# A change to a kernel

A Trainium2 kernel in raw Bass. Each change is traced through the code before it is run; then its result is given, and at the end why.

## The inputs

From the reference program:

~~~python
kernel_name = 'mk_early_fusion_d1_tok_img768_r4_b605f3'
~~~

The reference program's inputs, by name, type and shape:

~~~text
x: float32 [32, 3, 96, 96]
txt: float32 [32, 128, 192]
L0_tok_ln_gamma: float32 [3840]
L0_tok_ln_beta: float32 [3840]
L0_tok_W: float32 [192, 3840]
L0_tok_b: float32 [192]
L0_attn_w_key: float32 [512, 192]
L0_attn_w_value: float32 [512, 192]
L0_attn_w_query: float32 [512, 192]
L0_attn_w_gate: float32 [8, 192]
L0_attn_w_out: float32 [192, 512]
L0_ffn_norm_w: float32 [192]
L0_ffn_router_w: float32 [8, 192]
L0_ffn_gate_w: float32 [8, 384, 192]
L0_ffn_up_w: float32 [8, 384, 192]
L0_ffn_down_w: float32 [8, 192, 384]
~~~

## The kernel

This version passes the check below. Parts that the changes do not touch are left out, as marked.

~~~python
import itertools
from contextlib import ExitStack
import concourse.bass as bass
from concourse import mybir
ALU = mybir.AluOpType
ACT = mybir.ActivationFunctionType
AX = mybir.AxisListType
F32 = mybir.dt.float32
F32R = mybir.dt.float32r
BF16 = mybir.dt.bfloat16
I32 = mybir.dt.int32
U32 = mybir.dt.uint32
P = 128
B = 32
D = 192
# ... lines 16 to 18 left out
CH = 3
PARTS = 5
PFEAT = 16 * 16 * PARTS * CH
# ... lines 22 to 25 left out
CHUNK = 16
HEAD_S = 3 * CHUNK
CT_TILES = CHUNK // TQ
CHUNKS = -(-SEQ // CHUNK)
NH = 8
DK = 64
SPAD = CHUNKS * CHUNK
NE = 8
DE = 384
FC = DE // P
# ... lines 36 to 39 left out
D2 = D - P
LN_EPS = 1e-5
RMS_EPS = 1e-6
DECAY = 0.95
# ... lines 44 to 62 stand in the diff
TOKENS = B * SEQ
GROUP = 4
LOADS = (0, 1, 2, 4, 8, 12, 16, 20, 24, 28, 32, 36, 40, 41)
XC = D + NE
# ... lines 67 to 76 left out
class Steps:
    def __init__(self, eng, sem):
        self.eng, self.sem, self.base, self.n = eng, sem, 0, 0
    def mark(self, ins):
        self.n += 1
        return ins.then_inc(self.sem, 1)
    def wait(self):
        self.eng.wait_ge(self.sem, self.base + self.n)
    def wait_apart(self):
        self.wait()
        self.eng.nop(nofuse=True)
    def link(self, ins):
        self.mark(ins)
        self.wait()
def build(nc, pixels, bands, text, W, bias, attn_w, par, norm_w, router_w, gu_w, down_w, consts, out):
    with ExitStack() as ctx:
        ctx.enter_context(nc.allow_non_contiguous_dma("small transposed parameters"))
        base0 = nc.sbuf_base + (-nc.sbuf_base) % 64
        top = [base0]
        def at(name, shape, dt, offset):
            return nc.alloc_sbuf_tensor_at(name, shape, dt, offset=offset)
# ... lines 98 to 102 left out
        def sb(name, shape, dt=F32):
# ... lines 104 to 106 left out
            return at(name, shape, dt, room(n))
        def sem(name):
            return ctx.enter_context(nc.semaphore(name))
        r_w = room(NE * 3 * 2 * DE * 4 + NE * FC * 2 * D * 4)
        r_hres = room(TILES * D * 4)
        r_kv = room(2 * 2 * CHUNKS * P * 4)
        r_gh = room(2 * 2 * NH * D * 4)
        imgT = at("imgT", [P, 8, 4, CH, P], F32, r_w)
        band = [at(f"band{i}", [P, CH, 16, 64], F32, r_w + 49152 + 12288 * i) for i in range(2)]
        wraw = at("wraw", [P, WCOLS, D], F32, r_gh)
        aw = at("aw", [P, 3584], F32, r_gh)
# ... lines 118 to 121 left out
        x0 = at("x0", [P, D], F32, r_gh + 14336)
        x0n = at("x0n", [P, D], F32, r_gh + 15104)
        x0T = at("x0T", [DH, 2, SPAD], F32, r_gh + 15872)
        sqjunk = at("sqjunk", [P, CH, 16, 32], BF16, r_gh + 17280 + 1536)
        k0T, v0T = (at(n, [P, 4, SPAD], F32, r_gh + 17280 + 2816 * i) for i, n in enumerate(("k0T", "v0T")))
        r_wd = r_w + NE * 3 * 2 * DE * 4
        wa = at("wa", [P, NE * 3 * 2 * DE], F32R, r_w)
        wa5 = wa[:].rearrange("p (e r w f) -> p e r w f", e=NE, r=3, w=2)
        wd = at("wd", [P, NE * FC * 2 * D], F32R, r_wd)
        wd4 = wd[:].rearrange("p (g h d) -> p g h d", h=2, d=D)
        ring = [at(f"ring{i}", [P, DE], F32, r_gh + 18688 + 1536 * i) for i in range(RING)]
        wcT = at("wcT", [P, 24, 193], F32, r_kv)
# ... lines 134 to 140 stand in the diff
        sm = at("sm", [P, 512], F32, r_gh + 4096)
        arow = [at(f"arow{i}", [P, D], F32, r_gh + 6144 + 768 * i) for i in range(2)]
        crow = [at(f"crow{i}", [P, XC], F32, r_gh + 7680 + 800 * i) for i in range(2)]
        xfd = [at(f"xf{p}", [P, CT_TILES, DROW], F32, r_gh + 9280 + 3136 * p) for p in range(XBUF)]
        r_ffn = r_kv
        xh = [at(f"xh{i}", [P, 2 * P], F32R, r_ffn + 1024 * i) for i in range(2)]
        xl = [at(f"xl{i}", [P, 2 * P], F32R, r_ffn + 2048 + 1024 * i) for i in range(2)]
        sg = [at(f"sg{i}", [P, DE], F32, r_ffn + 4096 + 1536 * i) for i in range(2)]
        hh = [at(f"hh{i}", [P, DE], F32, r_ffn + 7168 + 1536 * i) for i in range(2)]
        hth = [at(f"hth{i}", [P, DE], F32R, r_ffn + 10240 + 1536 * i) for i in range(2)]
        htl = [at(f"htl{i}", [P, DE], F32R, r_ffn + 13312 + 1536 * i) for i in range(2)]
        ysb = [at(f"ysb{i}", [P, D], F32, r_ffn + 16384 + 768 * i) for i in range(2)]
        ylo = [at(f"ylo{i}", [P, D], F32, r_ffn + 17920 + 768 * i) for i in range(2)]
        yall = at("yall", [P, TILES * 2 * D], F32, r_w)
# ... lines 155 to 166 left out
        cst = sb("cst", [P, C_ALL])
        ident = sb("ident", [P, P])
        ltri = sb("ltri", [P, P], BF16)
        onesb = sb("onesb", [P, P], BF16)
        scb = sb("scb", [P, 2, D])
        sumwb, constb = scb[:, 0, :], scb[:, 1, :]
        onesf = sb("onesf", [P, P])
# ... lines 174 to 180 stand in the diff
        rwsc = sb("rwsc", [DH, 2, NE])
        gpick = sb("gpick", [P, CHUNKS, CHUNK])
        gsum = sb("gsum", [P, CHUNKS])
        kgate = sb("kgate", [P, CHUNKS])
# ... lines 185 to 205 left out
        xT = [at("xT0", [DH, 2, 512], F32, r_xT0), at("xT1", [DH, 2, 512], F32, r_gh)]
        tmp = [at(f"tmp{i}", [P, D], F32, r_xT0 + 2048 + 768 * i) for i in range(2)]
        zrow = sb("zrow", [P, DROW])
# ... lines 209 to 218 left out
        bank = [ctx.enter_context(nc.psum_tensor(f"bank{i}", [P, 512], F32)) for i in range(5)]
        pair = ctx.enter_context(nc.psum_tensor("pair", [P, 1024], F32))
        bank += [pair[:, 0:512], pair[:, 512:1024]]
        bank.append(ctx.enter_context(nc.psum_tensor("bank7", [P, 512], F32)))
        pair4 = pair[:].rearrange("p (k w) -> p k w", k=2)[:, :, 0:2 * AC].rearrange("p k (j w) -> p k j w", j=2)
# ... lines 224 to 239 stand in the diff
        s_ptok = sem("patch_tokens")
        s_v0, s_sd0, s_x0n, s_x0t, s_x0T = (sem(n) for n in ("var0", "std0", "x0_norm", "x0T_mm", "x0T_out"))
        s_wqc, s_rw8, s_h1, s_zpad = sem("queries_centred"), sem("router_in"), sem("text_normed"), sem("pads_zeroed")
        s_rsel, s_pick, s_head = sem("selection_ready"), sem("selection_mm"), sem("selection_out")
# ... lines 244 to 268 left out
        y_rows = ydram[0:2 * TOKENS, :].rearrange("(p n k) d -> p n (k d)", n=TILES, k=2)
        out_q = out.rearrange("b (n q) d -> q b n d", q=TQ)
        hres3 = hres.rearrange("p (n d) -> p n d", d=D)
        block = ctx.enter_context(nc.Block())
# ... lines 273 to 279 stand in the diff
            n = (SLOTS - max(ahead) - lo) // 2
            def there(k):
                return "".join(p for p, a in zip(parts, ahead) if 0 <= k + a < SLOTS)
# ... lines 283 to 312 left out
                eng.wait_ge(s_fin, t + n)
                for q in (2 * side, 2 * side + 1):
                    eng.dma_start(out_q[q][:, t:t + n, :], hres3[32 * q:32 * q + 32, t:t + n, :]).then_inc(s_out[side], 16)
# ... lines 316 to 334 stand in the diff
                sp.dma_start(band[i][:], bands[:, 2 + i]).then_inc(s_band[2 + i], 16)
            sp.wait_ge(s_sq, 30)
            sp.wait_ge(s_pat, PTILES)
            sp.dma_start(wd4[:, :, 1, :].bitcast(F32), down_w).then_inc(s_rawd, 16)
            for e in range(NE):
                sp.dma_start(wa5[:, e, 1].bitcast(F32), gu_w[0:P, e]).then_inc(s_rawm[e], 16)
            sp.wait_ge(s_kv, 4 * NH)
            for r in range(2 * NE):
                if r >= RING:
                    sp.wait_ge(s_lo, DOWN_UNITS + 3 * ((r - RING) // 2) + (r - RING) % 2 + 2)
                for half in range(2):
                    sp.dma_start(ring[r % RING][64 * half:64 * half + 64, :], gu_w[P:D, r // 2, r % 2]).then_inc(s_rawr[r % RING], 16)
            sp.dma_start(disp[NE * REGION:NE * REGION + P, :], zrow[:]).then_inc(s_zf, 16)
            sp.wait_ge(s_cnt, 1)
            for e in range(NE):
                n = sp.value_load(cti[0:1, 1, e:e + 1], min_val=0, max_val=TILES * P)
                sp.dma_start(disp[bass.ds(n + e * REGION, P), :], zrow[:]).then_inc(s_zf, 16)
            sp.wait_ge(s_zf, 16 * (NE + 1))
            sp.wait_ge(s_tab, 1)
            for p in range(XBUF):
                for j in range(4):
                    n = len([c for c in range(p, CHUNKS, XBUF) if 4 * c + j < TILES])
                    sp.wait_ge(s_scat[p][j], 32 * n)
            def load_slot(s, b, first=False):
                if not first:
                    sp.wait_ge(s_xst, s - 1)
                    sp.wait_ge(s_dest, s - 1)
                row = sp.value_load(tab[0:1, 0, bass.ds(s, 1)], min_val=0, max_val=NE * REGION)
                sp.dma_start(xs[b][:, 0:D], disp[bass.ds(row, P), 0:D]).then_inc(s_xs[b], 16)
                sp.dma_start(xs[b][:, D:2 * P + 3], disp[bass.ds(row, P), D1:DROW]).then_inc(s_xs[b], 16)
            load_slot(0, 0, True)
            load_slot(1, 1, True)
            with sp.Fori(0, SLOTS // 2 - 1) as i:
# ... lines 368 to 371 left out
            for b in range(2):
                sp.wait_ge(s_ys[b], 16 * ((SLOTS + 1 - b) // 2))
            for g in range(0, len(LOADS) - 1, 2):
                load_results(sp, g)
            store_results(sp, 0)
            for side in range(2):
                sp.wait_ge(s_out[side], 16 * 2 * -(-TILES // GROUP))
# ... lines 379 to 385 stand in the diff
            act.dma_start(nw8[:], norm_w.partition_broadcast(NE)).then_inc(s_rw8, 16)
            square_n = itertools.count(1)
            def square(out, src, k):
# ... lines 389 to 399 left out
                square(sqjunk[:, :, 0:8, 0:16], band[(i + 1) % 2][:, :, 0:8, 16 * j + 8:16 * j + 24], 12 * j + 3 * i + 3)
            def projection(n):
                act.wait_ge(s_k0, n + 1)
# ... lines 403 to 410 stand in the diff
                nc.scalar.activation(of_group(std1, g), of_group(mvt[:, :, 1], g), ACT.Sqrt,
                                     bias=cst[:, C_EPS:C_EPS + 1]).then_inc(s_sd1, 1)
            def add_norm(g):
                act.wait_ge(s_r1, g + 1)
                for t in LN_GROUPS[g]:
                    nc.scalar.activation(hres3[:, t, :], hres3[:, t, :], ACT.Identity, scale=a1[:, t:t + 1],
                                         bias=b1[:, t:t + 1]).then_inc(s_h1, 1)
            for p in range(9):
# ... lines 419 to 426 left out
                if p == 4:
                    act.wait_ge(s_v0, 1)
                    nc.scalar.activation(sx[:, 0:1], mv0[:, 1:2], ACT.Sqrt, bias=cst[:, C_EPS:C_EPS + 1]).then_inc(s_sd0, 1)
# ... lines 430 to 433 left out
            def keys(h):
                act.wait_ge(s_kv, h + 1)
                nc.scalar.copy(keysT[:, :, 3:CHUNKS, CHUNK * seat(h):CHUNK * seat(h) + CHUNK],
                               bank[4 + h % 4][0:DH, 0:2 * (SPAD - HEAD_S)].rearrange("p (m c s) -> p m c s", m=2, s=CHUNK)
# ... lines 438 to 441 left out
            nc.scalar.preload_act_table_set("sigmoid_and_others")
# ... lines 443 to 450 left out
            nc.scalar.preload_act_table_set("sqrt_and_others")
# ... lines 452 to 464 left out
            def rows(c):
# ... lines 466 to 468 left out
                nc.scalar.activation(crow[c % 2][:], bank[7][:, D:D + XC], ACT.Copy,
                                     scale=kgate[:, c:c + 1]).then_inc(s_rows, 1)
# ... lines 471 to 475 left out
            def std2(c):
                act.wait_ge(s_v2, c + 1)
                v = mv2[:, 0:nt(c), 1]
                nc.scalar.activation(sq[:, 0, 0:nt(c)], v, ACT.Sqrt, bias=cst[:, C_EPS:C_EPS + 1])
                nc.scalar.activation(sq[:, 1, 0:nt(c)], v, ACT.Sqrt, scale=1.0 + RMS_EPS,
                                     bias=cst[:, C_EPS + 1:C_EPS + 2]).then_inc(s_sd2, 1)
            def norm2(c):
# ... lines 483 to 487 left out
                nc.scalar.copy(xfd[x][:, 0:n, D + 1:DROW],
                               cst[:, C_DEST + 4 * c:C_DEST + 4 * c + n].unsqueeze(2).to_broadcast([P, n, 2]))
                nc.scalar.copy(xfd[x][:, 0:n, D], idxf[:, 8 * c:8 * c + 2 * n].rearrange("p (j k) -> p j k", k=2)[:, :, 0])
                for j in range(n):
                    nc.scalar.activation(xfd[c % XBUF][:, j, 0:D], hres3[:, 4 * c + j, :], ACT.Identity,
                                         scale=rs[:, c, 1, j:j + 1], bias=bb[:, c, 1, j:j + 1]).then_inc(s_xf, 1)
            def add_norm2(c):
                for j in range(nt(c)):
                    t = hres3[:, 4 * c + j, :]
                    nc.scalar.activation(t, t, ACT.Identity, scale=a2[:, c, j:j + 1],
                                         bias=bb[:, c, 0, j:j + 1]).then_inc(s_upd, 1)
            def high(n):
                if unit(n) is None:
                    if n == 0:
                        act.wait_ge(s_rawd, 16)
                    g = slice(6 * n, 6 * n + 6)
                    ins = nc.scalar.copy(wd4[:, g, 0, :], wd4[:, g, 1, :].bitcast(F32))
                else:
                    e, k = unit(n)
                    if k == 0:
                        act.wait_ge(s_rawm[e], 16)
                        ins = nc.scalar.activation(wa5[:, e, 0], wa5[:, e, 1].bitcast(F32), ACT.Copy, scale=nwab[:, 0:1])
                    else:
                        r = 2 * e + k - 1
                        act.wait_ge(s_rawr[r % RING], 32 * (r // RING + 1))
                        ins = nc.scalar.activation(wa5[:, e, 2, k - 1], ring[r % RING][:], ACT.Copy, scale=nwab[:, 1:2])
                ins.then_inc(s_hi, 1)
            act.wait_ge(s_kgr, 1)
            rows(0)
            rows(1)
            for c in range(CHUNKS):
# ... lines 519 to 530 left out
                if c + 2 < CHUNKS:
                    rows(c + 2)
# ... lines 533 to 541 left out
            nc.scalar.preload_act_table_set("silu_and_others")
            def step(k, b, parts="xsht"):
# ... lines 544 to 546 left out
                if "s" in parts:
                    act.wait_ge(s_gu, k + 2)
                    nc.scalar.activation(sg[1 - b][:], bank[2 * (1 - b)][:, 0:DE], ACT.Silu).then_inc(s_sg, 1)
                if "h" in parts:
                    act.wait_ge(s_ht, k + 1)
                    nc.scalar.copy(hth[b][:], bank[4][:, 0:DE]).then_inc(s_hth, 1)
# ... lines 553 to 565 left out
        def _(pool):
            pool.memset(onesf[:], 1.0).then_inc(s_pool, 1)
            pool.memset(ident[:], 0.0).then_inc(s_pool, 1)
# ... lines 569 to 571 left out
            pool.affine_select(out=ident[:], in_=ident[:], compare_op=ALU.not_equal, fill=1.0, base=0,
                               pattern=[[-1, P]], channel_multiplier=1)
            pool.affine_select(out=ltri[:], in_=ltri[:], compare_op=ALU.is_gt, fill=0.0, base=0,
                               pattern=[[1, P]], channel_multiplier=-1).then_inc(s_cons, 1)
# ... lines 576 to 593 left out
            with pool.Fori(0, SLOTS // 2) as i:
                for b in range(2):
                    store(2 * i + b, b)
            if SLOTS % 2:
# ... lines 598 to 630 stand in the diff
            ins.then_inc(s_spread, 1)
            def project(dst, w, hp, a, b):
                for m in range(2):
                    ins = pe.matmul(dst, w[:, m, P * hp:P * hp + P], x0T[:, m, a:b], start=(m == 0), stop=(m == 1))
# ... lines 635 to 650 left out
            def head_kv(which, hp):
                for m in range(2):
                    for o in range(2):
                        ins = pe.matmul(bank[4 + 2 * which + o][0:DH, 192 * m:192 * m + 192].rearrange(
                                            "p (c f) -> p c f", c=3)[:, :, CHUNK * hp:CHUNK * hp + CHUNK],
# ... lines 656 to 659 left out
            def turn(c, half):
                tiles = range(4 * c + 2 * half, 4 * c + min(nt(c), 2 * half + 2))
                pe.wait_ge(s_h1, 1 + max(NORMED.index(t) for t in tiles))
                if c or half:
                    pe.wait_ge(s_xT, 2 * c + half)
                for jj, t in enumerate(tiles):
                    for m in range(2):
# ... lines 667 to 673 stand in the diff
                ins = pe.transpose(bank[2][0:DH, P * m:P * m + P], x0n[:, DH * m:DH * m + DH], ident[:])
            ins.then_inc(s_x0t, 1)
            patch(7)
            pe.wait_ge(s_attw, 16)
# ... lines 678 to 683 left out
            patch(8)
# ... lines 685 to 690 left out
            def pick(tiles):
                a, n = tiles[0], len(tiles)
                pe.matmul(x0sel[:, :, a:a + n, :], onesf[:, 0:DH], selr[:, 1, a:a + n].unsqueeze(1).to_broadcast([P, 2, n, TQ]),
# ... lines 694 to 724 left out
            def rows(c):
                if c:
                    pe.wait_ge(s_rows, 2 * c)
                for k in range(4):
                    pe.transpose(bank[7][:, DH * k:DH * k + DH], (keysT, valsT)[k // 2][:, k % 2, c, :], ident[0:DH, 0:DH])
# ... lines 730 to 762 left out
            rows(0)
            scores(0)
            rows(1)
            pe.wait_ge(s_st0, 1)
            for c in range(CHUNKS):
# ... lines 768 to 795 left out
                if c + 2 < CHUNKS:
                    rows(c + 2)
# ... lines 798 to 811 left out
            def step(k, b, parts="xght"):
                if "x" in parts:
# ... lines 814 to 816 left out
                    for m in range(2):
                        ins = pe.transpose(bank[5][:, P * m:P * m + P], xs[b][:, P * m:P * m + P], ident[:])
                    ins.then_inc(s_xst, 1)
                if "g" in parts:
# ... lines 821 to 823 left out
                    for which in range(2):
                        high, low, rest = (wa[:, bass.ds(e * (6 * DE) + 2 * DE * r + DE * which, DE)] for r in range(3))
                        acc = bank[2 * o + which][:, 0:DE]
# ... lines 827 to 832 left out
                if "h" in parts:
# ... lines 834 to 836 left out
                    for c in range(FC):
                        ins = pe.transpose(bank[4][:, P * c:P * c + P], hh[b][:, P * c:P * c + P], ident[:])
# ... lines 839 to 853 left out
                    if not isinstance(k, int) or k + 3 < TAB:
                        pe.reg_load(gate_reg[1 - b], tab[0:1, 1, bass.ds(k + 3, 1)])
            pipeline(pe, step, "xght", (2, 1, 0, -1))
# ... lines 857 to 887 stand in the diff
            st.link(v.tensor_scalar(rwm[:], rwm[:], 1.0 / D, None, ALU.mult))
            v.tensor_scalar(rw8[:], rw8[:], rwm[:], None, ALU.subtract).then_inc(s_router, 1)
            st.mark(v.memset(eb[:], 0.0))
            st.link(v.memset(smask[:], 1.0))
            st.mark(v.memset(smask[:, :, 0:1], 0.0))
            st.mark(v.memset(top8[:], 0.0))
            st.mark(v.memset(rs[:], 1.0))
            st.mark(v.memset(mv0[:], 1.0))
            st.mark(v.memset(mvt[:, 3:5, :], 1.0))
            for i in range(2):
                st.mark(v.memset(nst[i][:], 0.0))
            st.mark(v.memset(ecs[:], 0.0))
            v.memset(x0T[:], 0.0).then_inc(s_zpad, 1)
            st.wait()
            v.wait_ge(s_spread, 2)
            st.mark(v.tensor_copy(scb[:].rearrange("p k d -> p (k d)"), bank[4][:, 0:2 * D]))
            router = bank[7][0:DH, 0:2 * NE].rearrange("p (m e) -> p m e", m=2)
# ... lines 905 to 910 stand in the diff
                i, j = p // 3, p % 3
                acc = bank[PATCH_BANK[p % 4]]
                v.wait_ge(s_sq, 4 * min(p + 1, 3) + 3 * max(0, p - 2))
                st.link(v.tensor_reduce(var, sc[:, j, 3 * i + 1:3 * i + 5], AX.X, ALU.add))
                st.link(v.tensor_scalar(var, var, 1.0 / PFEAT, LN_EPS, ALU.mult, ALU.add))
                v.wait_ge(s_pat, p + 1)
                st.link(v.tensor_scalar(mean, acc[:, D:D + 1], -1.0 / PFEAT, None, ALU.mult))
                st.link(v.tensor_tensor(q, mean, mean, ALU.mult))
                v.tensor_tensor(sd2[:, 16 + p:17 + p], var, q, ALU.subtract).then_inc(s_pv, 1)
                t = tmp[p % 2]
                v.scalar_tensor_tensor(out=t[:], in0=sumwb, scalar=mean, in1=acc[:, 0:D],
                                       op0=ALU.mult, op1=ALU.add).then_inc(s_patout, 1)
            def patch_norm(p):
# ... lines 924 to 928 left out
                for q4 in range(4):
                    tt = GRID * (3 * (q4 // 2) + i) + 3 * (q4 % 2) + j
                    a, o = 32 * q4, 32 * (tt % TQ)
                    ins = v.scalar_tensor_tensor(out=hres3[o:o + 32, tt // TQ, :], in0=t[a:a + 32, :],
                                                 scalar=inv[a:a + 32, :], in1=constb[a:a + 32, :],
                                                 op0=ALU.mult, op1=ALU.add)
                ins.then_inc(s_ptok, 1)
            def bn1(tiles, at):
                for t in tiles:
                    st.mark(v.bn_stats(stats[:, t - at, :], hres3[:, t, :]))
                st.wait_apart()
                for t in tiles:
                    ins = v.bn_aggr(mvt[:, t, :], stats[:, t - at, :])
# ... lines 942 to 946 left out
            def scale1(g):
                v.wait_ge(s_sd1, g + 1)
                std, inv, den, a, b, decayed, tok = (of_group(x, g) for x in (
                    std1, rstd1, den1, a1, b1, aD, cst[:, C_TOK:C_TOK + TILES]))
                st.wait()
                st.link(v.reciprocal(inv, std))
                ins = v.scalar_tensor_tensor(out=b, in0=of_group(mvt[:, :, 0], g), scalar=-1.0, in1=inv, op0=ALU.mult, op1=ALU.mult)
                if g < 4:
                    st.mark(ins)
                else:
                    st.link(ins)
                    shape = [P, 7, TQ] if g == 4 else [P, 2, 2, TQ]
                    sel = cst[:, C_SEL:C_SEL + TQ].unsqueeze(1)
                    if g == 5:
                        sel = sel.unsqueeze(1)
                    st.mark(v.tensor_tensor(of_group(selr[:, 0], g), sel.to_broadcast(shape),
                                            inv.unsqueeze(g - 2).to_broadcast(shape), ALU.mult))
                    v.tensor_tensor(of_group(selr[:, 1], g), sel.to_broadcast(shape),
                                    b.unsqueeze(g - 2).to_broadcast(shape), ALU.mult).then_inc(s_rsel, 1)
                v.tensor_scalar(a, inv, 1.0, None, ALU.add).then_inc(s_r1, 1)
                st.link(v.tensor_scalar(den, std, 1.0, None, ALU.add))
                st.link(v.reciprocal(den, den))
                st.mark(v.tensor_tensor(decayed, den, tok, ALU.mult))
            for p in range(9):
                if p > 5:
                    patch_norm(p - 1)
                if p == 8:
                    v.wait_ge(s_ptok, 8)
                    st.mark(v.bn_stats(stats[:, 7, :], hres3[:, 7, :]))
# ... lines 976 to 982 left out
                if p == 4:
                    v.wait_ge(s_x0, 16 * 4)
                    st.mark(v.bn_stats(stats2[:, 0, :], x0[:]))
# ... lines 986 to 988 left out
                    st.link(v.tensor_reduce(wqm[:], wq, AX.X, ALU.add))
                    st.link(v.tensor_scalar(wqm[:], wqm[:], 1.0 / D, None, ALU.mult))
                    v.tensor_tensor(wq, wq, wqm[:].unsqueeze(2).to_broadcast([P, 4, D]), ALU.subtract).then_inc(s_wqc, 1)
                if p == 5:
# ... lines 993 to 995 left out
                    v.tensor_scalar(x0n[:], x0[:], mv0[:, 0:1], sx[:, 2:3], ALU.subtract, ALU.mult).then_inc(s_x0n, 1)
# ... lines 997 to 1007 left out
            for t in (3, 4, 8):
                st.mark(v.bn_stats(stats[:, t, :], hres3[:, t, :]))
# ... lines 1010 to 1014 left out
            def vals(h):
                v.wait_ge(s_kv, NH + h + 1)
                v.tensor_copy(valsT[:, :, 3:CHUNKS, CHUNK * seat(h):CHUNK * seat(h) + CHUNK],
                              bank[4 + h % 4][0:DH, 0:2 * (SPAD - HEAD_S)].rearrange("p (m c s) -> p m c s", m=2, s=CHUNK)
# ... lines 1019 to 1028 left out
            st.link(v.tensor_tensor(gpick[:], bank[3][:, 0:SPAD].rearrange("p (c s) -> p c s", s=CHUNK),
                                    cst[:, C_PICK:C_PICK + CHUNK].unsqueeze(1).to_broadcast([P, CHUNKS, CHUNK]), ALU.mult))
            v.tensor_reduce(gsum[:], gpick[:], AX.X, ALU.add).then_inc(s_gs, 1)
# ... lines 1032 to 1034 left out
            v.tensor_tensor(kgate[:], kgate[:], cst[:, C_KEY:C_KEY + CHUNKS], ALU.mult).then_inc(s_kgr, 1)
# ... lines 1036 to 1041 left out
            st.wait()
            def mask(c):
                w = P * nt(c)
                v.wait_ge(s_sc, c + 1)
                v.tensor_tensor(sm[:, 0:w].rearrange("p (t b) -> p t b", b=B),
                                bank[0][:, 0:w].rearrange("p (t b) -> p t b", b=B),
                                cst[:, C_MASK:C_MASK + TQ * nt(c)].unsqueeze(2).to_broadcast([P, TQ * nt(c), B]),
                                ALU.mult).then_inc(s_sm, 1)
            def residual(c):
                for j in range(nt(c)):
# ... lines 1052 to 1054 left out
                    v.scalar_tensor_tensor(out=hres3[:, n, :], in0=pair4[:, j // 2, j % 2, 0:D], scalar=aD[:, n:n + 1],
                                           in1=hres3[:, n, :], op0=ALU.mult, op1=ALU.add).then_inc(s_h2, 1)
            def sums(c):
                a, b = -(-nt(c) // 2), min(2, nt(c))
                zz = z[:, 0:nt(c), :].rearrange("p (k j) e -> p k j e", k=a)
                st.link(v.tensor_tensor(zz, pair4[:, 0:a, 0:b, D:XC],
                                        aD[:, 4 * c:4 * c + nt(c)].rearrange("p (k j) -> p k j", k=a).unsqueeze(3)
                                        .to_broadcast([P, a, b, NE]), ALU.mult))
                v.tensor_tensor(zz, pair4[:, 0:a, 0:b, XC:AC], zz, ALU.add).then_inc(s_z, 1)
            def stats_2(c):
                v.wait_ge(s_h2, 4 * c + nt(c))
                for j in range(nt(c)):
                    st.mark(v.bn_stats(stats2[:, j, :], hres3[:, 4 * c + j, :]))
# ... lines 1068 to 1071 left out
            def picks(c):
                n = nt(c)
                v.wait_ge(s_z, c + 1)
                if c:
                    st.mark(v.tensor_copy(eb[:, :, 0], ecs[:, :, 4]))
                v.nop(nofuse=True)
                t8 = top8[:, 32 * c:32 * c + 8 * n].rearrange("p (j e) -> p j e", e=8)
                for j in range(n):
                    st.mark(v.max(t8[:, j, :], z[:, j, :]))
                st.wait_apart()
                for j in range(n):
                    st.mark(v.max_index(i8[:, j, :], t8[:, j, :], z[:, j, :]))
                st.wait()
# ... lines 1085 to 1087 left out
                st.link(v.tensor_tensor(ohv.rearrange("p (a e) -> p a e", e=NE),
                                        cst[:, C_EXP:C_EXP + NE].unsqueeze(1).to_broadcast([P, 2 * n, NE]),
                                        fi.unsqueeze(2).to_broadcast([P, 2 * n, NE]), ALU.is_equal))
                o4 = ohv.rearrange("p (j k e) -> p j k e", k=2, e=NE)
                st.link(v.tensor_tensor(eb[:, :, 1:1 + n].rearrange("p e j -> p j e"), o4[:, :, 0, :], o4[:, :, 1, :], ALU.add))
                v.tensor_tensor_scan(ecs[:].rearrange("p e j -> p (e j)"), smask[:].rearrange("p e j -> p (e j)"),
                                     eb[:].rearrange("p e j -> p (e j)"), 0.0, ALU.mult, ALU.add).then_inc(s_e, 1)
                v.wait_ge(s_e, c + 1)
            def places(c):
# ... lines 1097 to 1100 left out
                st.link(v.tensor_tensor(ohm[:, 0:16 * n].rearrange("p (j k e) -> p j k e", k=2, e=NE),
                                        oh[:, 0:16 * n].rearrange("p (j k e) -> p j k e", k=2, e=NE),
                                        bank[6][:, RK:RK + NE * n].rearrange("p (e j) -> p j e", e=NE).unsqueeze(2)
                                        .to_broadcast([P, n, 2, NE]), ALU.mult))
                st.link(v.tensor_reduce(rk, ohm[:, 0:16 * n].rearrange("p (a e) -> p a e", e=NE), AX.X, ALU.add))
# ... lines 1106 to 1108 left out
                v.scalar_tensor_tensor(out=posu[x][:, 0:2 * n], in0=fi, scalar=float(REGION), in1=rk,
                                       op0=ALU.mult, op1=ALU.add).then_inc(s_pos, 1)
            def scale2(c):
# ... lines 1112 to 1114 left out
                st.mark(v.tensor_scalar(a2[:, c, 0:n], rs[:, c, 0, 0:n], 1.0, None, ALU.add))
                v.scalar_tensor_tensor(out=bb[:, c, :, 0:n], in0=mv2[:, 0:n, 0].unsqueeze(1).to_broadcast([P, 2, n]),
                                       scalar=-1.0, in1=rs[:, c, :, 0:n], op0=ALU.mult, op1=ALU.mult).then_inc(s_s2, 1)
                v.wait_ge(s_s2, c + 1)
            def low(n):
# ... lines 1120 to 1123 left out
                else:
                    e, k = unit(n)
                    if k == 0:
                        raw = wa5[:, e, 1]
                        ins = v.scalar_tensor_tensor(out=raw, in0=raw.bitcast(F32), scalar=nwab[:, 0:1],
                                                     in1=wa5[:, e, 0].bitcast(F32), op0=ALU.mult, op1=ALU.subtract)
                    else:
                        both = wa5[64:P, e, 2, k - 1, :]
                        ins = v.scalar_tensor_tensor(out=both, in0=ring[(2 * e + k - 1) % RING][64:P, :], scalar=nwab[64:P, 1:2],
                                                     in1=both.bitcast(F32), op0=ALU.mult, op1=ALU.subtract)
# ... lines 1134 to 1150 left out
            st.mark(v.memset(one, 1.0))
            st.mark(v.tensor_scalar(cnt, bank[6][:, RK + 64:RK + 64 + NE], float(P - 1), None, ALU.add))
            v.tensor_copy(cti[:, 1, :], bank[6][:, RK + 64:RK + 64 + NE]).then_inc(s_cnt, 1)
            st.wait()
# ... lines 1155 to 1157 left out
            st.link(v.tensor_tensor_scan(cum, one, til, 0.0, ALU.mult, ALU.add))
            st.link(v.tensor_tensor(fst, cum, til, ALU.subtract))
            sl = cst[:, C_SLOT:C_SLOT + TAB]
            past = tabf[:]
            st.link(v.tensor_tensor(past, sl.unsqueeze(2).to_broadcast([P, TAB, NE]),
                                    cum.unsqueeze(1).to_broadcast([P, TAB, NE]), ALU.is_ge))
            st.link(v.tensor_reduce(slotf[:, 0, :], past, AX.X, ALU.add))
            st.link(v.tensor_tensor(past, past, til.unsqueeze(1).to_broadcast([P, TAB, NE]), ALU.mult))
            st.link(v.tensor_reduce(slotf[:, 1, :], past, AX.X, ALU.add))
            st.link(v.tensor_tensor(slotf[:, 1, :], sl, slotf[:, 1, :], ALU.subtract))
            st.link(v.tensor_scalar(slotf[:, 2, :], slotf[:, 0, :], float(REGION // P), None, ALU.mult))
            st.link(v.tensor_tensor(slotf[:, 1, :], slotf[:, 1, :], slotf[:, 2, :], ALU.add))
            st.link(v.tensor_scalar(slotf[:, 1, :], slotf[:, 1, :], float(P), float(NE * REGION), ALU.mult, ALU.min))
            st.link(v.tensor_scalar(slotf[:, 0, :], slotf[:, 0, :], float(NE - 1), None, ALU.min))
            st.mark(v.tensor_copy(tab[:, 0, :], slotf[:, 1, :]))
            v.tensor_copy(tab[:, 1, :], slotf[:, 0, :]).then_inc(s_tab, 1)
            st.wait()
            t4 = top8[:].rearrange("p (c j e) -> p c j e", j=4, e=8)
            t3 = top8[:, 0:8 * TILES].rearrange("p (n e) -> p n e", e=8)
            st.link(v.tensor_tensor(t4, t4, rs[:, :, 1, :].unsqueeze(3).to_broadcast([P, CHUNKS, 4, 8]), ALU.mult))
            st.link(v.tensor_copy(esum[:], t3[:, :, 0]))
            v.tensor_tensor(t3, t3, esum[:].unsqueeze(2).to_broadcast([P, TILES, 8]), ALU.subtract).then_inc(s_w, 1)
            v.wait_ge(s_exp, 1)
            st.link(v.tensor_reduce(esum[:], t3, AX.X, ALU.add))
            st.link(v.reciprocal(esum[:], esum[:]))
            st.link(v.tensor_tensor(wts[:].rearrange("p (n k) -> p n k", k=2), t3[:, :, 0:2],
                                    esum[:].unsqueeze(2).to_broadcast([P, TILES, 2]), ALU.mult))
            def step(k, b, parts="xght"):
                if "x" in parts:
                    v.wait_ge(s_xst, k + 3)
                    v.scalar_tensor_tensor(out=dest[:, bass.ds(k + 2, 1)], in0=xs[b][:, 2 * P:2 * P + 1],
                                           scalar=slotf[:, 0, bass.ds(k + 2, 1)],
                                           in1=xs[b][:, 2 * P + 1 + b:2 * P + 2 + b],
                                           op0=ALU.not_equal, op1=ALU.add).then_inc(s_dest, 1)
                    v.wait_ge(s_xh, k + 3)
                    v.tensor_tensor(xl[b][:], bank[5][:, 0:2 * P], xh[b][:].bitcast(F32), ALU.subtract).then_inc(s_xlo, 1)
                if "g" in parts:
                    o = 1 - b
                    v.wait_ge(s_sg, k + 2)
                    v.tensor_tensor(hh[o][:], sg[o][:], bank[2 * o + 1][:, 0:DE], ALU.mult).then_inc(s_hh, 1)
                if "h" in parts:
                    v.wait_ge(s_hth, k + 1)
                    v.tensor_tensor(htl[b][:], bank[4][:, 0:DE], hth[b][:].bitcast(F32), ALU.subtract).then_inc(s_htl, 1)
                if "t" in parts:
# ... lines 1202 to 1205 left out
                    v.tensor_tensor(ysb[o][:], bank[6 + o][:, 0:D], ylo[o][:], ALU.add).then_inc(s_y, 1)
            pipeline(v, step, "xght", (2, 1, 0, -1), peel=2)
            v.wait_ge(s_upd, TILES)
            for n in range(TILES):
                if n % 2 == 0:
                    pair = range(n, min(n + 2, TILES))
                    for a in pair:
                        if a in LOADS:
                            v.wait_ge(s_yg[LOADS.index(a)], 16)
                    for k in range(2):
                        for a in pair:
                            t, y = hres[:, D * a:D * (a + 1)], yall[:, 2 * D * a + D * k:2 * D * a + D * k + D]
                            ins = v.scalar_tensor_tensor(out=t, in0=y, scalar=wts[:, 2 * a + k:2 * a + k + 1], in1=t,
                                                         op0=ALU.mult, op1=ALU.add)
                            if k:
                                ins.then_inc(s_fin, 1)
                            else:
                                st.mark(ins)
                        st.wait()
_INS = ['x', 'txt', 'L0_tok_ln_gamma', 'L0_tok_ln_beta', 'L0_tok_W', 'L0_tok_b', 'L0_attn_w_key', 'L0_attn_w_value',
        'L0_attn_w_query', 'L0_attn_w_gate', 'L0_attn_w_out', 'L0_ffn_norm_w', 'L0_ffn_router_w', 'L0_ffn_gate_w',
        'L0_ffn_up_w', 'L0_ffn_down_w']
def shape_constants():
    import numpy as np
    c = np.zeros((P, C_ALL), np.float64)
    p = np.arange(P)
    step = p % CHUNK
    for k in range(CHUNKS):
        c[:, C_KEY + k] = WRITE * DECAY ** (-1.0 - (CHUNK * k + step))
# ... lines 1235 to 1245 stand in the diff
    c[:, C_PAD] = 2 * (TOKENS + p)
# ... lines 1247 to 1253 stand in the diff
def lay_out(inputs):
    import numpy as np
    x, txt = inputs["x"], inputs["txt"]
    quads = np.zeros((TQ, B, CH, 64, 64), np.float32)
# ... lines 1258 to 1261 left out
    quads = quads.reshape(P, CH, 64, 64)
    def pieces(f):
        g = f.reshape(-1, 16, 16, PARTS * CH)
        cols = []
        for dr in range(-1, 3):
            y = 8 * ((dr + 1) % 2)
            for s in range(2):
                part = (1 if s == 0 else 3) if dr <= 0 else (4 if s == 0 else 2)
                for c in range(CH):
                    cols.append(g[:, y:y + 8, :, CH * part + c])
            if dr in (0, 1):
                for c in range(CH):
                    cols.append(np.roll(g[:, 8 * dr:8 * dr + 8, :, c], 8, axis=2))
        return np.ascontiguousarray(np.stack(cols).transpose(3, 2, 0, 1).reshape(P, WCOLS, -1))
    heads = np.zeros((P, 3584), np.float32)
    for k, name in enumerate(("L0_attn_w_key", "L0_attn_w_value")):
        heads[:DH, 1024 * k:1024 * k + 1024] = inputs[name].T.reshape(2, DH, 512).transpose(1, 0, 2).reshape(DH, 1024)
    for k, w in enumerate((inputs["L0_attn_w_query"], inputs["L0_attn_w_out"].T)):
        heads[:, 2048 + 768 * k:2816 + 768 * k] = w.reshape(4, P, D).transpose(1, 0, 2).reshape(P, 768)
# ... lines 1281 to 1290 stand in the diff
        "text": txt.reshape(B, TILES - PTILES, TQ, D).transpose(2, 0, 1, 3).reshape(P, TILES - PTILES, D),
        "patch_w": pieces(inputs["L0_tok_W"]),
        "patch_b": inputs["L0_tok_b"][None],
        "attn_w": heads,
        "params": small,
        "norm_w": inputs["L0_ffn_norm_w"],
        "router_w": inputs["L0_ffn_router_w"],
        "gate_up_w": np.stack([inputs["L0_ffn_gate_w"], inputs["L0_ffn_up_w"]]).transpose(3, 1, 0, 2),
        "down_w": inputs["L0_ffn_down_w"].reshape(NE, D, FC, P).transpose(3, 0, 2, 1).reshape(P, NE * FC, D),
        "consts": shape_constants(),
    }
def kernel(**inputs):
    import numpy as np
# ... lines 1304 to 1307 left out
    laid = lay_out({name: np.asarray(inputs[name]) for name in _INS})
    for name in laid:
        a = np.ascontiguousarray(laid[name])
# ... lines 1311 to 1316 left out
~~~

## The check

Each version is built for the chip and then run in the instruction-level simulator with its race detector on. The run must end, and the outputs must be finite and agree with the reference within bounds. A version can fail by a data race, a semaphore race, a deadlock, NaN or inf, wrong values, a read of memory that it has not written, or a refusal by the build. The simulator fills memory that was never written with NaN and refuses most reads of bytes that still belong to an earlier tile.

## Change 1, to the kernel above

~~~diff
--- before.py
+++ after.py
@@ -44,19 +44,19 @@
 WRITE = 0.1
 C_KEY, C_TOK = 0, CHUNKS
 C_MASK = C_TOK + TILES
-C_STAT = C_MASK + CHUNK
-C_EXP = C_STAT + 24
+C_EXP = C_MASK + CHUNK
 C_SLOT = C_EXP + NE
 C_DEST = C_SLOT + TAB
 C_PAD = C_DEST + TILES
 C_EPS = C_PAD + 2
 C_SEL = C_EPS + 2
 C_PICK = C_SEL + TQ
-C_ONE = C_PICK + CHUNK
-C_ALL = C_ONE + 2
+C_ALL = C_PICK + CHUNK
 WCOLS = 30
+WPIECE = (0, 6, 15, 24, 30)
 Q_GATE, Q_NORM, Q_GB = 0, 2 * P, 2 * P + 2
-Q_ALL = Q_GB + 2 * WCOLS
+Q_STAT = Q_GB + 2 * WCOLS
+Q_ALL = Q_STAT + 24
 EARLY = (0, 1, 2, 5, 6)
 LATE = (3, 4, 7, 8)
 DROW = D + 3
@@ -134,7 +134,8 @@
         rw8 = at("rw8", [NE, D], F32, r_kv + 18560)
         nw8 = at("nw8", [NE, D], F32, r_kv + 19328)
         biasr = at("biasr", [1, D], F32, r_kv + 20096)
-        rowsb = at("rowsb", [2, 2, D], F32, r_kv + 20864)
+        red = at("red", [P, 2, D], F32, r_kv + 20864)
+        prod = at("prod", [P, WCOLS, D], F32, r_w + NE * 3 * 2 * DE * 4)
         keysT = at("keysT", [DH, 2, CHUNKS, P], F32, r_kv)
         valsT = at("valsT", [DH, 2, CHUNKS, P], F32, r_kv + 2 * CHUNKS * P * 4)
         hres = at("hres", [P, TILES * D], F32, r_hres)
@@ -174,7 +175,7 @@
         qpar = sb("qpar", [P, Q_ALL])
         wgR = qpar[0:DH, Q_GATE:Q_NORM].rearrange("p (m f) -> p m f", m=2)
         nwab = qpar[:, Q_NORM:Q_GB]
-        gb = qpar[:, Q_GB:Q_ALL].rearrange("p (c k) -> p c k", k=2)
+        gb = qpar[:, Q_GB:Q_STAT].rearrange("p (c k) -> p c k", k=2)
         selr = sb("selr", [P, 2, PTILES + 3, TQ])
         wqm = sb("wqm", [P, 4])
         rwm = sb("rwm", [NE, 1])
@@ -224,16 +225,17 @@
         RK = 2 * AC
         s_attw, s_cst, s_par, s_bias, s_txt, s_x0 = (sem(n) for n in (
             "attn_weights_in", "consts_in", "params_in", "bias_in", "text_in", "batch0_in"))
-        s_wraw = [sem(f"patch_weights_in{i}") for i in range(2)]
-        s_img = [sem(f"pixels_in{i}") for i in range(4)]
+        s_wraw = [sem(f"patch_weights_in{i}") for i in range(4)]
+        s_img = [sem(f"pixels_in{i}") for i in range(6)]
         s_band = [sem(f"band_in{i}") for i in range(4)]
         s_rawd, s_rawm = sem("raw_down_in"), [sem(f"raw_main_in{e}") for e in range(NE)]
         s_rawr = [sem(f"raw_rest_in{i}") for i in range(RING)]
         s_pool = sem("pool_steps")
         s_dve, s_act = sem("dve_steps"), sem("act_steps")
         s_cons = sem("pool_constants")
-        s_wprep, s_row, s_rowm, s_spread, s_rowout = (sem(n) for n in (
-            "patch_weights_ready", "row_mm", "rows_masked", "row_spread", "row_out"))
+        s_wprep, s_prod, s_red, s_spread = (sem(n) for n in (
+            "patch_weights_ready", "beta_products", "rows_reduced", "row_spread"))
+        s_zrow = sem("zeros_ready")
         s_router = sem("router_centred")
         s_sq = sem("squares")
         s_pat, s_patout, s_pv, s_psd = sem("patch_mm"), sem("patch_read"), sem("patch_var"), sem("patch_std")
@@ -273,7 +275,7 @@
         def seat(h):
             return NH // 2 * (h % 2) + h // 2
         def wcol(dr):
-            return 6 * (dr + 1) + (0, 0, 3, 6)[dr + 1]
+            return WPIECE[dr + 1]
         def pipeline(eng, step, parts, ahead, peel=0):
             first, last = -max(ahead), SLOTS - 1 - min(ahead)
             lo = -min(ahead) + (-min(ahead)) % 2 + peel
@@ -316,19 +318,29 @@
         head_bank = (bank[0][:, 0:4 * HEAD_S], bank[2][:, P:P + 4 * HEAD_S])
         @block.sync
         def _(sp):
-            for i in range(2):
-                sp.dma_start(wraw[:, 15 * i:15 * i + 15, :], W[:, 15 * i:15 * i + 15, :]).then_inc(s_wraw[i], 16)
-            for i in range(2):
-                sp.dma_start(imgT[:, 2 * i:2 * i + 2], pixels[:, 2 * i:2 * i + 2]).then_inc(s_img[i], 16)
+            def weights_in(i):
+                a, b = WPIECE[i], WPIECE[i + 1]
+                sp.dma_start(wraw[:, a:b, :], W[:, a:b, :]).then_inc(s_wraw[i], 16)
+            def pixels_in(i, rows, cols):
+                sp.dma_start(imgT[:, rows, cols], pixels[:, rows, cols]).then_inc(s_img[i], 16)
+            sp.dma_start(qpar[:], par).then_inc(s_par, 16)
+            weights_in(0)
+            weights_in(1)
+            pixels_in(0, slice(0, 2), slice(0, 2))
+            weights_in(2)
+            pixels_in(1, slice(2, 4), slice(0, 2))
+            weights_in(3)
+            pixels_in(2, slice(0, 4), 2)
             for i in range(2):
                 sp.dma_start(band[i][:], bands[:, i]).then_inc(s_band[i], 16)
-            sp.dma_start(imgT[:, 4:6], pixels[:, 4:6]).then_inc(s_img[2], 16)
+            pixels_in(3, slice(0, 4), 3)
+            pixels_in(4, slice(4, 6), slice(0, 4))
             sp.dma_start(hres3[:, PTILES:TILES, :], text).then_inc(s_txt, 16)
-            sp.wait_ge(s_wprep, 1)
-            sp.wait_ge(s_row, 1)
+            sp.wait_ge(s_wprep, 4)
+            sp.wait_ge(s_prod, WCOLS)
             for q in range(TQ):
                 sp.dma_start(x0[32 * q:32 * q + 32, :], text[32 * q]).then_inc(s_x0, 16)
-            sp.dma_start(imgT[:, 6:8], pixels[:, 6:8]).then_inc(s_img[3], 16)
+            pixels_in(5, slice(6, 8), slice(0, 4))
             sp.dma_start(aw[:], attn_w).then_inc(s_attw, 16)
             for i in range(2):
                 sp.wait_ge(s_sq, 12 + 9 * i)
@@ -379,7 +391,6 @@
         @block.scalar
         def _(act):
             steps = Steps(act, s_act)
-            act.dma_start(qpar[:], par).then_inc(s_par, 16)
             act.dma_start(cst[:], consts).then_inc(s_cst, 16)
             act.dma_start(biasr[:], bias).then_inc(s_bias, 16)
             act.dma_start(rw8[:], router_w).then_inc(s_rw8, 16)
@@ -403,8 +414,14 @@
                 to = (k0T, v0T)[n // 2]
                 nc.scalar.copy(to[:, 2 * (n % 2):2 * (n % 2) + 2, HEAD_S:SPAD],
                                bank[PROJ_BANK[n]][:, 0:2 * (SPAD - HEAD_S)].rearrange("p (k s) -> p k s", k=2)).then_inc(s_k0out, 1)
-            act.wait_ge(s_wprep, 1)
-            act.wait_ge(s_row, 1)
+            nc.scalar.preload_act_table_set("sqrt_and_others")
+            act.wait_ge(s_par, 16)
+            for k in range(WCOLS):
+                if k in WPIECE:
+                    act.wait_ge(s_wraw[WPIECE.index(k)], 16)
+                nc.scalar.activation(prod[:, k, :], wraw[:, k, :], ACT.Copy, scale=gb[:, k, 1:2]).then_inc(s_prod, 1)
+            act.wait_ge(s_prod, WCOLS)
+            act.wait_ge(s_wprep, 4)
             squares(0)
             def std_text(g):
                 act.wait_ge(s_v1, g + 1)
@@ -598,33 +615,27 @@
                 store(SLOTS - 1, 0)
         @block.tensor
         def _(pe):
-            pe.wait_ge(s_par, 16)
-            for k in range(WCOLS):
-                if k % 15 == 0:
-                    pe.wait_ge(s_wraw[k // 15], 16)
-                pe.matmul(bank[4][0:2, 0:D], gb[:, k, :], wraw[:, k, :], start=(k == 0), stop=False)
-            pe.wait_ge(s_cst, 16)
-            pe.wait_ge(s_bias, 16)
-            pe.matmul(bank[4][0:2, 0:D], cst[0:1, C_ONE:C_ONE + 2], biasr[:], start=False, stop=True).then_inc(s_row, 1)
             def patch(p):
                 i, j = p // 3, p % 3
-                if p == 0:
-                    pe.wait_ge(s_wprep, 1)
-                    pe.wait_ge(s_img[0], 16)
-                if j == 0:
-                    pe.wait_ge(s_img[i + 1], 16)
+                if p:
+                    pe.wait_ge(s_img[1 + j if i == 0 else 3 + i], 16)
                 if p >= 4:
                     pe.wait_ge(s_patout, p - 3)
                 for k in range(24):
                     dr, s, c = k // 6, k // 3 % 2, k % 3
+                    if p == 0 and k % 6 == 0:
+                        pe.wait_ge(s_wprep, dr + 1)
+                        if k % 12 == 0:
+                            pe.wait_ge(s_img[k // 12], 16)
                     ins = pe.matmul(bank[PATCH_BANK[p % 4]][:, 0:193], imgT[:, 2 * i + dr, j + s, c, :], wcT[:, k, :],
                                     start=(k == 0), stop=(k == 23))
                 ins.then_inc(s_pat, 1)
             patch(0)
-            pe.wait_ge(s_rowm, 1)
-            pe.matmul(bank[4][:, 0:2 * D], onesf[0:2, :], rowsb[:].rearrange("p k d -> p (k d)"), start=True, stop=True
+            patch(1)
+            pe.wait_ge(s_red, 2)
+            pe.wait_ge(s_cons, 1)
+            pe.matmul(bank[4][:, 0:2 * D], onesf[:], red[:].rearrange("p k d -> p (k d)"), start=True, stop=True
                       ).then_inc(s_spread, 1)
-            pe.wait_ge(s_cons, 1)
             pe.wait_ge(s_router, 1)
             for m in range(2):
                 ins = pe.transpose(bank[7][0:DH, NE * m:NE * m + NE], rw8[:, DH * m:DH * m + DH], ident[0:NE, 0:NE])
@@ -667,7 +678,7 @@
                         ins = pe.transpose(bank[1][0:DH, 256 * m + P * jj:256 * m + P * jj + P],
                                            hres3[:, t, DH * m:DH * m + DH], ident[:])
                 ins.then_inc(s_t, 1)
-            for p in range(1, 7):
+            for p in range(2, 7):
                 patch(p)
             pe.wait_ge(s_x0n, 1)
             for m in range(2):
@@ -857,31 +868,33 @@
         @block.vector
         def _(v):
             st = Steps(v, s_dve)
-            v.wait_ge(s_cst, 16)
-            st.mark(v.tensor_copy(wcT[:, :, D:D + 1], cst[:, C_STAT:C_STAT + 24].unsqueeze(2)))
             v.wait_ge(s_par, 16)
+            st.mark(v.tensor_copy(wcT[:, :, D:D + 1], qpar[:, Q_STAT:Q_ALL].unsqueeze(2)))
             for dr in range(-1, 3):
-                if dr in (-1, 1):
-                    v.wait_ge(s_wraw[(dr + 1) // 2], 16)
+                v.wait_ge(s_wraw[dr + 1], 16)
                 k, w = 6 * (dr + 1), wcol(dr)
-                st.mark(v.tensor_tensor(wcT[:, k:k + 6, 0:D], wraw[:, w:w + 6, :],
-                                        gb[:, w:w + 6, 0].unsqueeze(2).to_broadcast([P, 6, D]), ALU.mult))
+                ins = v.tensor_tensor(wcT[:, k:k + 6, 0:D], wraw[:, w:w + 6, :],
+                                      gb[:, w:w + 6, 0].unsqueeze(2).to_broadcast([P, 6, D]), ALU.mult)
                 if dr in (0, 1):
-                    st.wait()
+                    st.link(ins)
                     for s in range(2):
                         a = 64 * (1 - s)
                         for c in range(CH):
                             dst = wcT[a:a + 64, k + 3 * s + c, 0:D]
-                            st.mark(v.scalar_tensor_tensor(out=dst, in0=wraw[a:a + 64, w + 6 + c, :],
-                                                           scalar=gb[a:a + 64, w + 6 + c, 0:1], in1=dst,
-                                                           op0=ALU.mult, op1=ALU.add))
-            st.wait()
-            v.memset(zrow[:], 0.0).then_inc(s_wprep, 1)
-            v.wait_ge(s_wprep, 1)
-            v.wait_ge(s_cons, 1)
-            v.wait_ge(s_row, 1)
-            v.tensor_tensor(rowsb[:], bank[4][0:2, 0:D].unsqueeze(1).to_broadcast([2, 2, D]),
-                            ident[0:2, 0:2].unsqueeze(2).to_broadcast([2, 2, D]), ALU.mult).then_inc(s_rowm, 1)
+                            ins = v.scalar_tensor_tensor(out=dst, in0=wraw[a:a + 64, w + 6 + c, :],
+                                                         scalar=gb[a:a + 64, w + 6 + c, 0:1], in1=dst,
+                                                         op0=ALU.mult, op1=ALU.add)
+                            if s == 0 or c < CH - 1:
+                                st.mark(ins)
+                    st.wait()
+                ins.then_inc(s_wprep, 1)
+            v.wait_ge(s_wprep, 4)
+            v.tensor_reduce(red[:, 0, :], wcT[:, :, 0:D].rearrange("p k d -> p d k"), AX.X, ALU.add).then_inc(s_red, 1)
+            v.wait_ge(s_prod, WCOLS)
+            st.link(v.tensor_reduce(red[:, 1, :], prod[:].rearrange("p k d -> p d k"), AX.X, ALU.add))
+            v.wait_ge(s_bias, 16)
+            v.tensor_tensor(red[0:1, 1, :], red[0:1, 1, :], biasr[:], ALU.add).then_inc(s_red, 1)
+            v.memset(zrow[:], 0.0).then_inc(s_zrow, 1)
             v.wait_ge(s_rw8, 32)
             st.link(v.tensor_tensor(rw8[:], rw8[:], nw8[:], ALU.mult))
             st.link(v.tensor_reduce(rwm[:], rw8[:], AX.X, ALU.add))
@@ -905,6 +918,8 @@
             for i in range(2):
                 st.mark(v.tensor_copy(nst[i][:, :, XC:AC], router))
             v.tensor_copy(rwsc[:], router).then_inc(s_ns, 1)
+            v.wait_ge(s_zrow, 1)
+            v.wait_ge(s_cst, 16)
             st.link(v.tensor_copy(zrow[:, D + 1:DROW], cst[:, C_PAD:C_PAD + 2]))
             mean, var, q = (sd2[:, 25 + k:26 + k] for k in range(3))
             def patch_out(p):
@@ -1235,11 +1250,6 @@
     for n in range(TILES):
         c[:, C_TOK + n] = DECAY ** (TQ * n + p // B)
     c[:, C_MASK:C_MASK + CHUNK] = step[:, None] < np.arange(CHUNK)[None]
-    right = p >= 64
-    for k in range(24):
-        dr, s = k // 6 - 1, k // 3 % 2
-        inner = (right if s == 0 else ~right) if dr in (0, 1) else np.zeros(P, bool)
-        c[:, C_STAT + k] = 1.0 + inner
     c[:, C_EXP:C_EXP + NE] = np.arange(NE)
     c[:, C_SLOT:C_SLOT + TAB] = np.arange(TAB)
     c[:, C_DEST:C_DEST + TILES] = 2 * (np.arange(TILES)[None] + TILES * p[:, None])
@@ -1247,7 +1257,6 @@
     c[:, C_PAD + 1] = 2 * (TOKENS + P + p)
     c[:, C_SEL:C_SEL + TQ] = p[:, None] == B * np.arange(TQ)[None]
     c[:, C_PICK:C_PICK + CHUNK] = step[:, None] == np.arange(CHUNK)[None]
-    c[0, C_ONE + 1] = 1.0
     c[:, C_EPS] = LN_EPS
     c[:, C_EPS + 1] = RMS_EPS * LN_EPS
     return c.astype(np.float32)
@@ -1281,10 +1290,14 @@
     small = np.zeros((P, Q_ALL), np.float32)
     small[:DH, Q_GATE:Q_NORM] = np.repeat(inputs["L0_attn_w_gate"].reshape(4, 2, D).transpose(1, 0, 2).reshape(NH, D).T.reshape(2, DH, NH), CHUNK, axis=2
                                           ).transpose(1, 0, 2).reshape(DH, 2 * P)
+    right = np.arange(P) >= 64
+    for k in range(24):
+        dr, s = k // 6 - 1, k // 3 % 2
+        small[:, Q_STAT + k] = 1.0 + (dr in (0, 1)) * (right if s == 0 else ~right)
     small[:, Q_NORM] = inputs["L0_ffn_norm_w"][:P]
     small[:, Q_NORM + 1] = np.tile(inputs["L0_ffn_norm_w"][P:], 2)
-    small[:, Q_GB::2] = pieces(inputs["L0_tok_ln_gamma"][None])[:, :, 0]
-    small[:, Q_GB + 1::2] = pieces(inputs["L0_tok_ln_beta"][None])[:, :, 0]
+    small[:, Q_GB:Q_STAT:2] = pieces(inputs["L0_tok_ln_gamma"][None])[:, :, 0]
+    small[:, Q_GB + 1:Q_STAT:2] = pieces(inputs["L0_tok_ln_beta"][None])[:, :, 0]
     return {
         "pixels": quads.reshape(P, CH, 8, 8, 4, 16).transpose(5, 3, 2, 4, 1, 0).reshape(P, 8, 4, CH, P),
         "bands": quads.reshape(P, CH, 4, 16, 64).transpose(0, 2, 1, 3, 4),
~~~

### Trace

**Step 1. Hunks in order.**
- Constants: `C_STAT` and `C_ONE` leave `cst`. `WPIECE` and `Q_STAT` arrive, and `qpar` gains 24 columns.
- Buffers: `rowsb` becomes `red` [P,2,D] at r_kv+20864. `prod` [P,30,D] is new at r_w+73728. `gb` now ends at `Q_STAT`.
- Semaphores: `s_wraw` has 4 and `s_img` 6. `s_row`, `s_rowm`, `s_rowout` go; `s_prod`, `s_red`, `s_zrow` come.
- `wcol` reads `WPIECE`.
- SP: `qpar` moves here, the weights arrive in four pieces and the pixels in six, and the waits change.
- ACT: table preload, 30 products, new waits.
- PE: the row matmuls go, `patch` waits per piece, `patch(1)` runs before the spread, and the spread uses 128 rows.
- DVE: `s_wprep` is raised per piece, `red` is reduced, the bias is added, and the `cst` wait moves later.
- Host: the statistics columns move from consts to params.

**Step 2. Do the host columns still line up?** `Q_STAT = Q_GB + 60`. `small[:, Q_GB:Q_STAT:2]` names 30 columns and `Q_GB + 1:Q_STAT:2` names the other 30. The statistic is 1.0 plus a boolean that is nonzero only for dr 0 and 1, the same formula as in the removed loop. `cst` loses 26 columns and `qpar` gains 24, so SBUF does not grow there. `WPIECE` gives wcol 0, 6, 15, 24; the old formula gave 0, 6, 12+3 and 18+6. These are equal, and `pieces` lays out 6+9+9+6.

**Step 3. Does `prod` lie on something live?** `imgT` takes 8·4·3·128·4 = 49152 bytes of r_w, and the two bands 12288 each, ending at 73728. `NE * 3 * 2 * DE * 4` is 73728, so `prod` starts there and takes 23040, inside the 36864 bytes of `wd`. The first printed write over it is the `wd4[:, :, 1, :]` DMA, after `sp.wait_ge(s_pat, PTILES)`. PE issues patch 2 onwards only after `pe.wait_ge(s_red, 2)`, and the reduce of `prod` precedes that increment. The DMA therefore follows the read. Some buffer declarations are left out and cannot be compared.

**Step 4. Does `red` fit?** The spacing of `k0T`, 2816 = 4·SPAD·4, gives SPAD 176 and CHUNKS 11, so r_kv is 22528 bytes. `red` ends at 20864+1536 = 22400. `biasr` ends at 20864 and does not meet it. `valsT` covers r_kv+11264 to 22528 and overlaps `red`. Its printed writer `vals(h)` waits for `s_kv`, which PE raises after the spread has read `red`. The bytes are those of `rowsb`, now on all partitions.

**Step 5. DVE preparation, by hand.** After `v.wait_ge(s_par, 16)` the statistic column is copied from `qpar`.
- dr=-1: wait `s_wraw[0]`, multiply pieces 0..5 into k 0..5, `s_wprep` = 1.
- dr=0: wait `s_wraw[1]` (columns 6..14), multiply 6..11 into k 6..11. `st.link(ins)` orders that before the in-place adds of columns 12..14. Five adds are marked; the sixth stays unmarked and carries `s_wprep` = 2, so it has one increment.
- dr=1 repeats with 15..23 and raises 3. dr=2 takes 24..29 and raises 4.

Does value 2 cover the five earlier adds, and value 1 the statistic copy? The Trainium skill (PSUM page) calls the VectorE queue strict FIFO, and increments on engine instructions fire at their completion. The kernel publishes `tab[:, 0, :]` the same way, through a later instruction's `s_tab`, but the weight rests on the FIFO. The `st.wait()` printed between the last add and `ins.then_inc` only adds a wait after it; the increment still belongs to the add.

**Step 6. PE reads in patch 0.** Inside `patch`, `dr` is k//6, so k=0,6,12,18 wait for `s_wprep` 1,2,3,4, exactly the groups read. k=0 waits `s_img[0]` (rows 0-1, columns 0-1) and k=12 waits `s_img[1]` (rows 2-3). Patch 0 reads rows 0..3, columns 0..1: covered. Patch 1 waits `s_img[2]` (column 2), patch 2 `s_img[3]` (column 3), patches 3..5 `s_img[4]` (rows 4-5), patches 6..8 `s_img[5]` (rows 6-7). Patch 8 reads rows 4..7: covered. Each semaphore has one DMA of 16, so no wait can be met by another transfer.

**Step 7. Is the spread arithmetic the same?** `red[:, 0, :]` sums the 24 columns of `wcT` with the D statistic excluded. The three extra pieces go to partitions 64..127 for s=0 and 0..63 for s=1, so each partition gets each extra piece once. The sum is gamma times all 30 pieces. `red[:, 1, :]` sums `prod`, beta times all 30. `biasr` is added on partition 0 only, so `onesf[:]` adds it once. The output is 384 fp32 columns, 1536 bytes, within bank 4. The in-place bias add follows `st.link` of the reduce and `s_bias`; both inputs start at partition 0. Both reduces read SBUF in fp32 with ordinary element strides.

**Step 8. ACT products.** k=0,6,15,24 are in `WPIECE` and wait `s_wraw[0..3]`. `scale=gb[:, k, 1:2]` is a [P,1] operand, legal for ACTIVATE, and `s_par` was waited for. `s_prod` reaches 30, the value that ACT, DVE and SP await. `squares` then writes `sqjunk` at r_gh+18816, over `wraw`. ACT's own reads are closed by `s_prod` and DVE's by `s_wprep` 4. The SP writes to `x0` and `aw` have both waits too, and PE reads `wraw` no more. The DVE memset of `x0T` follows its own `s_prod` wait.

**Step 9. Waits that went away.** PE no longer waits for `s_cst`, `s_par`, `s_bias`. It gets `qpar` through `s_wprep`, which follows DVE's `s_par` wait. DVE reads `cst` first at the `zrow` copy, after the new `v.wait_ge(s_cst, 16)`. No printed DVE line between reads it. ACT's printed `C_EPS` readers follow DVE signals raised after that point. DVE dropped `s_cons`, but PE waits for it before the spread and DVE waits for `s_spread`. `onesf` is written on Pool before the instruction that raises `s_cons`; the removed path gave it the same cover, and lines 569 to 571 are left out. `zrow` memset and copy are separated by `s_zrow`.

**Step 10. Can patch 1 ahead of the spread block or clobber?** Patches 0..3 have no `s_patout` wait, so PE reaches the spread without DVE draining anything. DVE needs only ACT and DMA for `s_red` 2, and ACT needs only DMA for `s_prod`. `s_router` follows on DVE without PE. No cycle. `PATCH_BANK` is left out. Patch 1 now finishes before the spread writes bank 4; patch 2 and later keep their place after it.

**Step 11. Weighing.** Semaphores net plus four, against 256 in the chip, total not visible. The riskiest new access is ACT's reading of `wraw` into `prod`, with `x0`, `aw`, `sqjunk` and `x0T` later over `wraw` and `down_w` over `prod`. `sp.wait_ge(s_prod, WCOLS)` closes `x0` and `aw`, `pe.wait_ge(s_red, 2)` closes `down_w`, and ACT's and DVE's own waits of step 8 close `sqjunk` and `x0T`. No printed line leads to a fault; remaining doubt lies in hidden buffers and constants. The forecast is a pass.

Verdict before the run: it passes the check (chance of passing: 85 in 100).

### Result

The version passed the check. It also gave the right result on a Trainium2 chip.

## Why change 1 passed

A near version failed with a data race:

~~~text
RaceCondition: Single-core race (core 0)
READ(onesf_112) without proper synchronization with prior op WRITE(onesf_112) which is Pool instruction #5, but this READ is only synchronized with Pool instructions through #4.
Prior Instruction I-1276 :  PL Memset out=[dt.float32@onesf_112_set:[[128, 128], [1, 128]]] mode=Const constant=1065353216  update:S[pool_steps]++1
Current Instruction I-1724 :  PE Matmult wait:S[rows_reduced]>=2 out=[dt.float32@bank4_set:[[512, 128], [1, 384]]] in=[dt.float32@red_69_set:[[384, 128], [1, 384]], dt.float32@onesf_112_set:[[128, 128], [1, 128]]] start_tensor_calc=True stop_tensor_calc=True tile_size=(128, 128) tile_position=(0, 0)  update:S[row_spread]++1
~~~

From that version to this one:

~~~diff
--- before.py
+++ after.py
@@ -634,7 +634,7 @@
             patch(1)
             pe.wait_ge(s_red, 2)
+            pe.wait_ge(s_cons, 1)
             pe.matmul(bank[4][:, 0:2 * D], onesf[:], red[:].rearrange("p k d -> p (k d)"), start=True, stop=True
                       ).then_inc(s_spread, 1)
-            pe.wait_ge(s_cons, 1)
             pe.wait_ge(s_router, 1)
             for m in range(2):
~~~

The near version broke at the spread matmul, whose operand `onesf[:]` Pool fills with `pool.memset(onesf[:], 1.0).then_inc(s_pool, 1)`. Before the change, PE reached that matmul through `pe.wait_ge(s_rowm, 1)`, and DVE raised `s_rowm` only after `v.wait_ge(s_cons, 1)`, so Pool's constants were ordered at second hand. The change removes that DVE wait. The new signal `s_red` comes from reduces of `wcT` and `prod` and a bias add, and nothing on that printed path waits for Pool.

Here `pe.wait_ge(s_cons, 1)` stands ahead of the matmul. `s_cons` is raised by the `affine_select` on `ltri`, issued on Pool after the memset. That its value covers the memset, the passing run accepts.

In the near version the same wait stood after the matmul. The message names exactly that pair: I-1276, the memset updating `pool_steps`, and I-1724, the matmul waiting only for `rows_reduced` at 2. The memset is Pool instruction #5, while PE's read was ordered only through #4. The rule comes from the message: a read by another engine needs proper synchronization that reaches the write. The overview skill page agrees that engines synchronize only through semaphores.

The trace in hindsight. Step 9 decided it: it saw that DVE dropped `s_cons`, that "PE waits for it before the spread", and that `onesf` is written earlier on Pool. Step 11 has one false figure: the overview page gives 256 semaphores per NeuronCore, not per chip, which does not bear on the forecast. Step 11 ranks the `wraw` and `prod` overlays as riskiest, while the near run broke at `onesf`; that is a ranking, and the access was closed. Steps 3, 4 and 10 leave hidden buffers and `PATCH_BANK` open, and step 9 leaves the Pool lines before `s_cons` open; the pass settles these for the simulator's check, and the chip run separately gave the right result.

To carry over. When a change removes an engine's step from a chain of signals, list every wait that step made on behalf of later readers, such as a constant from Pool, and check that each one still reaches the reading engine, directly or at second hand, before its first read.
